# A change to a kernel

A Trainium2 kernel in raw Bass. Each change is traced through the code before it is run; then its result is given, and at the end why.

## The inputs

From the reference program:

~~~python
kernel_name = 'mk_adaln_ffn_d1_seqx_r2_e0f863'
~~~

The reference program's inputs, by name, type and shape:

~~~text
x: float32 [16, 512, 512]
itok_B_0_2: int32 [16]
L0_cond_W1: float32 [512, 128]
L0_cond_b1: float32 [128]
L0_cond_v: float32 [128]
L0_ffn_ln_gamma: float32 [512]
L0_ffn_ln_beta: float32 [512]
L0_ffn_fc1_q: int32 [512, 2048]
L0_ffn_fc1_scales: float32 [4, 2048]
L0_ffn_fc1_bias: float32 [2048]
L0_ffn_fc2_q: int32 [2048, 512]
L0_ffn_fc2_scales: float32 [16, 512]
L0_ffn_fc2_bias: float32 [512]
~~~

## The kernel

This version passes the check below.

~~~python
from contextlib import ExitStack
import concourse.bass as bass
from concourse import mybir
ALU = mybir.AluOpType
ACT = mybir.ActivationFunctionType
AX_X = mybir.AxisListType.X
F32 = mybir.dt.float32
F32R = mybir.dt.float32r
I32 = mybir.dt.int32
P = 128
Q = 32
NEG = -1e30
EPS = 1e-5
def build(nc, x, itok, cond_w, cond_b, cond_v, gamma, beta, fc1_q, fc1_s, fc1_b, fc2_q, fc2_s, fc2_b, out):
    B, S, D = x.shape
    F = fc1_q.shape[1]
    NJ = S // P
    ND = D // P
    NF = F // P
    NG = NF // ND
    assert cond_w.shape == [D, P] or tuple(cond_w.shape) == (D, P)
    assert S == 512 and D == 512 and NJ == 4 and ND == 4 and NF == 16 and B % 2 == 0
    SLOT = 514
    POOL_CONSTS = 25
    A_STEPS = 62
    with ExitStack() as ctx:
        def sb(name, shape, dt=F32):
            return ctx.enter_context(nc.sbuf_tensor(name, shape, dt))
        def sem(name):
            return ctx.enter_context(nc.semaphore(name))
        with ExitStack() as raw:
            q1, s1, q2, s2 = (raw.enter_context(nc.sbuf_tensor(name, shape, dt)) for name, shape, dt in (
                ("fc1_codes", [P, ND, F], I32), ("fc1_scaled", [P, ND, F], F32),
                ("fc2_codes", [P, NF, D], I32), ("fc2_scaled", [P, NF, D], F32)))
        w1_hi = sb("w1_hi", [P, ND, F], F32R)
        w1_lo = sb("w1_lo", [P, ND, F], F32R)
        w2_hi = sb("w2_hi", [P, NF, D], F32R)
        w2_lo = sb("w2_lo", [P, NF, D], F32R)
        wc_hi = sb("wc_hi", [P, ND, P], F32R)
        wc_lo = sb("wc_lo", [P, ND, P], F32R)
        hT_hi = sb("hT_hi", [P, ND, S], F32R)
        hT_lo = sb("hT_lo", [P, ND, S], F32R)
        xt = [sb(f"x{p}", [P, NJ, D]) for p in range(2)]
        scratch = sb("scratch", [P, NJ * SLOT])
        xs_hi = sb("xs_hi", [P, D], F32R)
        xs_lo = sb("xs_lo", [P, D], F32R)
        with ExitStack() as shared:
            h_f = [shared.enter_context(nc.sbuf_tensor(f"h_f{i}", [P, S], F32)) for i in range(2)]
        part_hi = sb("part_hi", [P, S], F32R)
        part_lo = sb("part_lo", [P, S], F32R)
        coef = sb("coef", [P, S], F32R)
        u_rows = sb("u_rows", [P, D], F32R)
        u_sums = sb("u_sums", [P, P], F32R)
        e_cols = sb("e_cols", [P, NJ, P], F32R)
        y_f = [sb(f"y_f{i}", [P, S]) for i in range(2)]
        y_hi = [sb(f"y_hi{i}", [P, S], F32R) for i in range(2)]
        y_lo = [sb(f"y_lo{i}", [P, S], F32R) for i in range(2)]
        b2h = sb("b2h", [P, D])
        ident = sb("ident", [P, P])
        v_bc = sb("v_bc", [P, P])
        sgn = sb("sgn", [P, P])
        sgn_blk = sb("sgn_blk", [P, NJ])
        pen_sel = sb("pen_sel", [P, NJ])
        pen_own = sb("pen_own", [P, NJ])
        ones = sb("ones", [P, P], F32R)
        b1c = sb("b1c", [P, 1])
        v_col = sb("v_col", [P, 1])
        gam = sb("gam", [P, ND])
        bet = sb("bet", [P, ND])
        b1 = sb("b1", [P, NF])
        tok_i = sb("tok_i", [P, B], I32)
        tok = sb("tok", [P, B])
        is0 = sb("is0", [P, B])
        is1 = sb("is1", [P, B])
        row_i = sb("row_i", [P, NJ], I32)
        row_f = sb("row_f", [P, NJ])
        row_a = sb("row_a", [P, NJ])
        row_b = sb("row_b", [P, NJ])
        par = sb("par", [P, B, 8])
        cur = sb("cur", [P, 8])
        pen_p = sb("pen_p", [P, P])
        columns4 = sb("columns4", [P, 13 * NJ])
        taken = iter(range(13))
        def small():
            k = next(taken)
            return columns4[:, k * NJ:(k + 1) * NJ]
        pen_c = small()
        blk_max = small()
        s_col = small()
        e_arg = small()
        e_f = small()
        m_sel = small()
        m_col = sb("m_col", [P, 1])
        dcnt = small()
        e_tot = sb("e_tot", [Q, 2])
        c_row = small()
        stats = sb("stats", [P, NJ, 6])
        mv = sb("mv", [P, NJ, 2])
        ve = small()
        nt = small()
        rs_i = small()
        rstd = [small() for _ in range(2)]
        th = scratch[:, 0:S]
        sc_row = scratch[:, SLOT:SLOT + S]
        fwd = scratch[:, 2 * SLOT:2 * SLOT + S + 1]
        bwd = scratch[:, 3 * SLOT:3 * SLOT + S + 1]
        p_f = scratch[:, 2 * SLOT:2 * SLOT + S]
        c_f = scratch[:, 3 * SLOT:3 * SLOT + S]
        u_part = scratch[0:Q, SLOT:SLOT + S]
        u_f = scratch[0:Q, 2 * SLOT:2 * SLOT + S]
        pooled = [scratch[:, J * SLOT:J * SLOT + D] for J in range(NJ)]
        wc_f = scratch[:, SLOT:SLOT + ND * P]
        def by_block(ap):
            return ap.rearrange("p (j n) -> p j n", j=NJ)
        def f32(ap):
            return ap.bitcast(F32)
        def bank(name):
            return ctx.enter_context(nc.psum_tensor(name, [P, 512], F32))
        z_ps = [bank(f"z_ps{r}") for r in range(NJ)]
        y_ps = [bank(f"y_ps{i}") for i in range(2)]
        a_ps = [bank(f"a_ps{i}") for i in range(2)]
        cond_in = sem("cond_in")
        const_in = sem("const_in")
        tok_in = sem("tok_in")
        bias_in = sem("bias_in")
        x_in = [[sem(f"x_in{p}_{J}") for J in range(NJ)] for p in range(2)]
        stored = [sem(f"stored{J}") for J in range(NJ)]
        pool_const = sem("pool_const")
        dve_const = sem("dve_const")
        dve_step = sem("dve_step")
        cond_ready = sem("cond_ready")
        w_in = [sem(f"w_in{g}") for g in range(2 * ND)]
        codes_f = sem("codes_f")
        w_unit = [sem(f"w_unit{g}") for g in range(2 * ND)]
        xt_tr = sem("xt_tr")
        xt_hi = sem("xt_hi")
        xt_ready = sem("xt_ready")
        at_done = sem("at_done")
        tanh_done = sem("tanh_done")
        sc_mm = sem("sc_mm")
        sc_ready = sem("sc_ready")
        args_ready = sem("args_ready")
        exp_done = sem("exp_done")
        e_ready = sem("e_ready")
        pc_ready = sem("pc_ready")
        xs_ready = sem("xs_ready")
        xs_used = sem("xs_used")
        usum_done = sem("usum_done")
        usum_ready = sem("usum_ready")
        dsum_done = sem("dsum_done")
        c_ready = sem("c_ready")
        u_moved = sem("u_moved")
        u_ready = sem("u_ready")
        pz_done = sem("pz_done")
        pooled_done = sem("pooled_done")
        res_added = sem("res_added")
        bias_added = sem("bias_added")
        h_ready = sem("h_ready")
        h_tr = sem("h_tr")
        h_affine = sem("h_affine")
        hT_hi_done = sem("hT_hi_done")
        hT_done = sem("hT_done")
        fc1_done = sem("fc1_done")
        silu_done = sem("silu_done")
        yhi_done = sem("yhi_done")
        split_done = sem("split_done")
        fc2_done = sem("fc2_done")
        final_done = sem("final_done")
        last_rows = sem("last_rows")
        LAST = 2 * NF - 4
        PE_PLAN = {3: [("T", 0)], 4: [("AT", 0), ("T", 1)], 5: [("AT", 1), ("T", 2)], 6: [("AT", 2), ("T", 3)],
                   7: [("AT", 3)], 8: [("SC", 0)], 14: [("U", 0), ("USUM", 0)], 16: [("U", 1)], 17: [("U", 2), ("DSUM", 0)],
                   18: [("U", 3)], 20: [("PZ", 0)], 21: [("PZ", 1)], 22: [("PZ", 2)], 23: [("PZ", 3)]}
        ACT_PLAN = {3: [("XT", 0)], 4: [("XT", 1)], 5: [("XT", 2)], 6: [("XT", 3)], 7: [("TANH", 0)],
                    8: [("SC", 0)], 12: [("EXP", 0)], 18: [("U", 0)], 20: [("PZ", 0)], 21: [("PZ", 1)],
                    22: [("PZ", 2)], 23: [("PZ", 3)]}
        DVE_PLAN = {3: [("XT", 0)], 4: [("XT", 1)], 5: [("XT", 2)], 6: [("XT", 3)], 7: [("PAR", 0)],
                    8: [("SCAN", 0)], 9: [("COLS", 0)], 10: [("ROWMAX", 0)], 11: [("ARGS", 0), ("XS", 0)],
                    12: [("E", 0)], 13: [("PC", 0)], 14: [("USUM", 0)], 15: [("XS", 1)], 16: [("XS", 2)],
                    17: [("XS", 3), ("DSUM", 0)], 18: [("U", 0), ("XS", 4)], 20: [("XS", 5), ("LN", 0)],
                    21: [("XS", 6), ("LN", 1)], 22: [("XS", 7), ("LN", 2)], 23: [("LN", 3)], 24: [("RSTD", 0)],
                    25: [("H", 0)]}
        PE_FIRST = [("T", 0), ("T", 1), ("AT", 0), ("T", 2), ("AT", 1), ("T", 3), ("AT", 2), ("AT", 3), ("SC", 0),
                    ("U", 0), ("U", 1), ("U", 2), ("U", 3), ("USUM", 0), ("DSUM", 0),
                    ("PZ", 0), ("PZ", 1), ("PZ", 2), ("PZ", 3)]
        ACT_FIRST = [("XT", 0), ("XT", 1), ("XT", 2), ("XT", 3), ("TANH", 0), ("C", 0), ("SC", 0), ("C", 1), ("H", 0),
                     ("C", 2), ("H", 1), ("EXP", 0), ("C", 3), ("H", 2), ("U", 0), ("H", 3), ("C", 4), ("PZ", 0), ("PZ", 1),
                     ("PZ", 2), ("PZ", 3)]
        DVE_FIRST = [("XT", 0), ("XT", 1), ("XS", 0), ("XT", 2), ("XS", 1), ("XT", 3), ("XS", 2), ("PAR", 0),
                     ("SCAN", 0), ("COLS", 0), ("ROWMAX", 0), ("ARGS", 0), ("XS", 3), ("E", 0), ("PC", 0),
                     ("USUM", 0), ("U", 0), ("L", 0), ("DSUM", 0), ("L", 1), ("LN", 0), ("LN", 1), ("LN", 2), ("LN", 3),
                     ("RSTD", 0), ("H", 0), ("L", 3)]
        POOL_FIRST = [("D", 0), ("D", 1), ("D", 2), ("D", 3), ("L", 2)]
        DVE_LATE = {0: [("D", 5)], 1: [("L", 5)], 2: [("D", 6)], 4: [("L", 6)], 5: [("D", 7)], 20: [("L", 7)]}
        ACT_LATE = {0: [("H", 5)], 3: [("H", 6)], 8: [("H", 7)]}
        def is_first(a):
            return isinstance(a, int) and a == 0
        def is_last(b):
            return isinstance(b, int) and b == B - 1
        def xs_buffers(a, n):
            return (hT_hi[:, n, :], hT_lo[:, n, :]) if is_first(a) else (xs_hi[:], xs_lo[:])
        def xs_count(a, n):
            return n if is_first(a) else a * 8 - 4 + n
        def xt_buffers(a, s):
            if is_first(a) and s % 2:
                return y_ps[0], y_hi[0], y_lo[0]
            return a_ps[0], part_hi, part_lo
        def xt_behind(a):
            return 2 if is_first(a) else 1
        def w_lo_part(engine, e, g):
            _, wf, hi, lo = w_views(g)
            e.wait_ge(w_unit[g], 2)
            if g < ND:
                engine.tensor_tensor(lo, wf, f32(hi), ALU.subtract).then_inc(w_unit[g], 1)
            else:
                engine.scalar_tensor_tensor(lo, wf, 0.5, f32(hi), ALU.mult, ALU.subtract).then_inc(w_unit[g], 1)
        def w_views(g):
            if g < ND:
                return q1[:, g, :], s1[:, g, :], w1_hi[:, g, :], w1_lo[:, g, :]
            rows = slice((g - ND) * NG, (g - ND + 1) * NG)
            return tuple(t[:, rows, :].rearrange("p k d -> p (k d)") for t in (q2, s2, w2_hi, w2_lo))
        block = ctx.enter_context(nc.Block())
        @block.sync
        def _(sp):
            x_dram = x.rearrange("b (j p) d -> (b j) p d", p=P)
            out_dram = out.rearrange("b (j p) d -> (b j) p d", p=P)
            def load_x(a, p):
                for J in range(NJ):
                    sp.dma_start(xt[p][:, J, :], x_dram[bass.ds(a * NJ + J, 1), :, :].rearrange("a p d -> p (a d)")).then_inc(x_in[p][J], 16)
            def store(b, p, J):
                sp.wait_ge(final_done, b * NJ + (J + 1))
                sp.dma_start(out_dram[bass.ds(b * NJ + J, 1), :, :].rearrange("a p d -> p (a d)"), xt[p][:, J, :]).then_inc(stored[J], 16)
            sp.dma_start(tok_i[:], itok.rearrange("(o d) -> o d", o=1).to_broadcast([P, B])).then_inc(tok_in, 16)
            sp.dma_start(wc_f.rearrange("p (c a) -> p c a", c=ND), cond_w.rearrange("(c p) a -> p c a", p=P)).then_inc(cond_in, 16)
            load_x(0, 0)
            sp.dma_start(v_col[:], cond_v.rearrange("(p o) -> p o", o=1)).then_inc(cond_in, 16)
            sp.dma_start(b1c[:], cond_b.rearrange("(p o) -> p o", o=1)).then_inc(cond_in, 16)
            sp.dma_start(gam[:], gamma.rearrange("(c p) -> p c", p=P), allow_slow_non_contiguous=True).then_inc(const_in, 16)
            sp.dma_start(bet[:], beta.rearrange("(c p) -> p c", p=P), allow_slow_non_contiguous=True).then_inc(const_in, 16)
            sp.dma_start(b1[:], fc1_b.rearrange("(c p) -> p c", p=P), allow_slow_non_contiguous=True).then_inc(const_in, 16)
            sp.dma_start(b2h[:], fc2_b.rearrange("(o d) -> o d", o=1).to_broadcast([P, D])).then_inc(bias_in, 16)
            for c in range(ND):
                sp.dma_start(q1[:, c, :], fc1_q[c * P:(c + 1) * P, :]).then_inc(w_in[c], 16)
                sp.dma_start(s1[:, c, :], fc1_s[c:c + 1, :].to_broadcast([P, F])).then_inc(w_in[c], 16)
            for g in range(ND):
                rows = slice(g * NG, (g + 1) * NG)
                sp.dma_start(q2[:, rows, :], fc2_q[g * NG * P:(g + 1) * NG * P, :].rearrange("(k p) d -> p k d", p=P)).then_inc(w_in[ND + g], 16)
                sp.dma_start(s2[:, rows, :], fc2_s[rows, :].rearrange("(o k) d -> o k d", o=1).to_broadcast([P, NG, D])).then_inc(w_in[ND + g], 16)
            load_x(1, 1)
            def turn(b, p):
                for J in range(NJ):
                    store(b - 1, p, J)
                for J in range(NJ):
                    sp.wait_ge(stored[J], b * 16)
                    sp.dma_start(xt[p][:, J, :], x_dram[bass.ds((b + 1) * NJ + J, 1), :, :].rearrange("a p d -> p (a d)")).then_inc(x_in[p][J], 16)
            with sp.Fori(0, B // 2 - 1) as i:
                turn(i * 2 + 1, 0)
                turn(i * 2 + 2, 1)
            for b in (B - 2, B - 1):
                for J in range(NJ):
                    store(b, b % 2, J)
            for J in range(NJ):
                sp.wait_ge(stored[J], 16 * B)
        @block.gpsimd
        def _(pool):
            done = [0]
            def link(ins):
                done[0] += 1
                ins.then_inc(pool_const, 1)
                pool.wait_ge(pool_const, done[0])
            link(nc.gpsimd.memset(ident[:], 0.0))
            link(nc.gpsimd.affine_select(out=ident[:], in_=ident[:], compare_op=ALU.not_equal, fill=1.0, base=0,
                                         pattern=[[-1, P]], channel_multiplier=1))
            link(nc.gpsimd.iota(row_i[:], pattern=[[P, NJ]], base=0, channel_multiplier=1))
            link(nc.gpsimd.memset(sgn[:], 0.0))
            link(nc.gpsimd.affine_select(out=sgn[:], in_=sgn[:], compare_op=ALU.is_ge, fill=1.0, base=0,
                                         pattern=[[-1, P]], channel_multiplier=1))
            link(nc.gpsimd.affine_select(out=sgn[:], in_=sgn[:], compare_op=ALU.is_ge, fill=-1.0, base=0,
                                         pattern=[[1, P]], channel_multiplier=-1))
            link(nc.gpsimd.memset(sgn_blk[:], 0.0))
            link(nc.gpsimd.memset(pen_sel[:], 0.0))
            link(nc.gpsimd.memset(pen_own[:], 0.0))
            for q in range(4):
                rows = slice(32 * q, 32 * q + 32)
                link(nc.gpsimd.affine_select(out=sgn_blk[rows, :], in_=sgn_blk[rows, :], compare_op=ALU.is_ge,
                                             fill=1.0, base=0, pattern=[[-1, NJ]], channel_multiplier=1))
                link(nc.gpsimd.affine_select(out=sgn_blk[rows, :], in_=sgn_blk[rows, :], compare_op=ALU.is_ge,
                                             fill=-1.0, base=0, pattern=[[1, NJ]], channel_multiplier=-1))
                link(nc.gpsimd.affine_select(out=pen_sel[rows, :], in_=pen_sel[rows, :], compare_op=ALU.is_equal,
                                             fill=NEG, base=0, pattern=[[1, NJ]], channel_multiplier=-1))
                link(nc.gpsimd.affine_select(out=pen_own[rows, :], in_=pen_own[rows, :], compare_op=ALU.not_equal,
                                             fill=NEG, base=0, pattern=[[1, NJ]], channel_multiplier=-1))
            assert done[0] == POOL_CONSTS
            def residual(a, p, J):
                pool.wait_ge(pooled_done, a * NJ + (J + 1))
                nc.gpsimd.tensor_tensor(xt[p][:, J, :], xt[p][:, J, :], pooled[J], ALU.add).then_inc(res_added, 1)
            def bias(a, p, J):
                pool.wait_ge(res_added, a * NJ + (J + 1))
                nc.gpsimd.tensor_tensor(xt[p][:, J, :], xt[p][:, J, :], b2h[:], ALU.add).then_inc(bias_added, 1)
            def stage_a(a, p):
                for J in range(NJ):
                    residual(a, p, J)
                if is_first(a):
                    scale_codes(ND)
                for J in range(NJ):
                    bias(a, p, J)
            pool.wait_ge(bias_in, 16)
            link(nc.gpsimd.tensor_scalar(b2h[:], b2h[:], 0.5, None, ALU.mult))
            def scale_codes(g):
                q, sc, _, _ = w_views(g)
                pool.wait_ge(codes_f, g + 1)
                nc.gpsimd.tensor_tensor(sc, q.bitcast(F32), sc, ALU.mult).then_inc(w_unit[g], 1)
            for name, g in POOL_FIRST:
                if name == "D":
                    scale_codes(g)
                else:
                    w_lo_part(nc.gpsimd, pool, g)
            stage_a(0, 0)
            with pool.Fori(0, B // 2 - 1) as i:
                stage_a(i * 2 + 1, 1)
                stage_a(i * 2 + 2, 0)
            stage_a(B - 1, 1)
        @block.scalar
        def _(act):
            def copy(o, i):
                return nc.scalar.activation(o, i, ACT.Copy)
            def xt_hi_part(a, s):
                act.wait_ge(xt_tr, a * NJ + (s + 1))
                if s >= xt_behind(a):
                    act.wait_ge(at_done, a * NJ + (s + 1 - xt_behind(a)))
                bank, hi, _ = xt_buffers(a, s)
                copy(hi[:], bank[:]).then_inc(xt_hi, 1)
            def tanh(a, _):
                if is_first(a):
                    act.wait_ge(cond_in, 16 * 3)
                act.wait_ge(at_done, a * NJ + NJ)
                nc.scalar.activation(th, a_ps[1][:], ACT.Tanh, bias=b1c[:, 0:1]).then_inc(tanh_done, 1)
            def scores(a, _):
                act.wait_ge(sc_mm, a + 1)
                copy(sc_row, a_ps[0][:]).then_inc(sc_ready, 1)
            def exps(a, _):
                act.wait_ge(args_ready, a + 1)
                nc.scalar.activation(e_f[:], e_arg[:], ACT.Exp).then_inc(exp_done, 1)
                nc.scalar.activation(c_f, c_f, ACT.Exp, bias=m_col[:, 0:1]).then_inc(exp_done, 1)
                for J in range(NJ):
                    blk = p_f[:, J * P:(J + 1) * P]
                    nc.scalar.activation(blk, blk, ACT.Exp, bias=s_col[:, J:J + 1]).then_inc(exp_done, 1)
            def move_u(a, _):
                act.wait_ge(xs_used, xs_count(a, NJ))
                copy(u_part, a_ps[0][Q:2 * Q, :]).then_inc(u_moved, 1)
            def pool_rows(a, J):
                if J == 0:
                    act.wait_ge(c_ready, a + 1)
                act.wait_ge(pz_done, a * NJ + (J + 1))
                nc.scalar.activation(pooled[J], a_ps[J % 2][:], ACT.Copy, scale=c_row[:, J:J + 1]).then_inc(pooled_done, 1)
            def h_scaled(a, c):
                act.wait_ge(h_tr, a * ND + (c + 1))
                if c >= 2:
                    act.wait_ge(hT_done, a * ND + (c - 1))
                nc.scalar.activation(h_f[c % 2][:], a_ps[c % 2][:], ACT.Identity, bias=bet[:, c:c + 1],
                                     scale=gam[:, c:c + 1]).then_inc(h_affine, 1)
            steps = {"XT": xt_hi_part, "TANH": tanh, "SC": scores, "EXP": exps, "U": move_u, "PZ": pool_rows}
            def silu(b, k):
                act.wait_ge(fc1_done, b * NF + (k + 1))
                if k >= 2 or not is_first(b):
                    act.wait_ge(split_done, b * NF + (k - 1))
                nc.scalar.activation(y_f[k % 2][:], y_ps[k % 2][:], ACT.Silu, bias=b1[:, k:k + 1]).then_inc(silu_done, 1)
            def float_codes(g):
                q = w_views(g)[0]
                act.wait_ge(w_in[g], 32)
                nc.scalar.activation(q.bitcast(F32), q, ACT.Copy, bias=-128.0).then_inc(codes_f, 1)
            def w_hi_part(g):
                _, wf, hi, _ = w_views(g)
                act.wait_ge(w_unit[g], 1)
                nc.scalar.activation(hi, wf, ACT.Copy, scale=1.0 if g < ND else 0.5).then_inc(w_unit[g], 1)
            def ffn(b, with_a, first=False):
                for k in range(2):
                    if first:
                        silu(b, k)
                    else:
                        act.wait_ge(fc1_done, b * NF + (k + 1))
                        act.wait_ge(split_done, b * NF + (k - 1))
                        nc.scalar.activation(y_f[k % 2][:], y_ps[k % 2][:], ACT.Silu,
                                             bias=b1[:, k:k + 1]).then_inc(silu_done, 1)
                for h in range(LAST):
                    if h % 2 == 0:
                        silu(b, h // 2 + 2)
                    if first:
                        for _, g in ACT_LATE.get(h, []):
                            w_hi_part(g)
                    if with_a:
                        for name, n in ACT_PLAN.get(h, []):
                            steps[name](b + 1, n)
                if with_a:
                    for c in range(ND):
                        h_scaled(b + 1, c)
            for name, n in ACT_FIRST:
                if name == "H":
                    w_hi_part(n)
                elif name == "C":
                    float_codes(n)
                else:
                    steps[name](0, n)
            act.wait_ge(const_in, 16 * 3)
            for c in range(ND):
                h_scaled(0, c)
            w_hi_part(ND)
            ffn(0, True, True)
            ffn(1, True)
            with act.Fori(1, B // 2 - 1) as i:
                ffn(i * 2, True)
                ffn(i * 2 + 1, True)
            ffn(B - 2, True)
            ffn(B - 1, False)
        @block.vector
        def _(dve):
            v = nc.vector
            done = [0]
            def link(ins):
                done[0] += 1
                ins.then_inc(dve_const, 1)
                dve.wait_ge(dve_const, done[0])
            link(v.memset(f32(e_cols[:]), 0.0))
            link(v.memset(f32(u_rows[3 * Q:, :]), 0.0))
            link(v.memset(f32(u_sums[3 * Q:, :]), 0.0))
            link(v.memset(f32(ones[:]), 1.0))
            dve.wait_ge(tok_in, 16)
            link(v.tensor_copy(tok[:], tok_i[:]))
            link(v.tensor_scalar(is0[:], tok[:], 0.0, None, ALU.is_equal))
            link(v.tensor_scalar(is1[:], tok[:], 1.0, None, ALU.is_equal))
            link(v.tensor_tensor(par[:, :, 0], is1[:], is0[:], ALU.subtract))
            link(v.tensor_scalar(par[:, :, 1], tok[:], 0.0, NEG, ALU.not_equal, ALU.mult))
            link(v.tensor_scalar(par[:, :, 2], tok[:], 1.0, NEG, ALU.not_equal, ALU.mult))
            link(v.tensor_scalar(par[:, :, 3], par[:, :, 0], 0.0, NEG, ALU.not_equal, ALU.mult))
            dve.wait_ge(pool_const, 3)
            link(v.tensor_copy(row_f[:], row_i[:]))
            link(v.tensor_scalar(row_a[:], row_f[:], float(S - 2), None, ALU.subtract))
            link(v.tensor_scalar(row_b[:], row_f[:], -1.0, 1.0, ALU.mult, ALU.add))
            for J in range(NJ):
                cnt = par[:, :, 4 + J]
                link(v.tensor_scalar(cnt, is0[:], row_a[:, J:J + 1], float(S - 1), ALU.mult, ALU.add))
                link(v.scalar_tensor_tensor(cnt, is1[:], row_b[:, J:J + 1], cnt, ALU.mult, ALU.add))
            dve.wait_ge(cond_in, 16 * 3)
            link(v.tensor_copy(v_bc[:], v_col[:, 0:1].to_broadcast([P, P])))
            wc_flat = [t[:].rearrange("p c a -> p (c a)") for t in (wc_hi, wc_lo)]
            link(v.tensor_copy(wc_flat[0], wc_f))
            v.tensor_tensor(wc_flat[1], wc_f, f32(wc_flat[0]), ALU.subtract).then_inc(cond_ready, 1)
            class Chain:
                def __init__(self, a):
                    self.base, self.n = (0 if is_first(a) else a * A_STEPS - 4), 0
                def count(self, ins):
                    self.n += 1
                    ins.then_inc(dve_step, 1)
                def wait(self):
                    dve.wait_ge(dve_step, self.base + self.n)
                def __call__(self, ins):
                    self.count(ins)
                    self.wait()
            def xt_lo_part(a, s, p, ch):
                dve.wait_ge(xt_hi, a * NJ + (s + 1))
                bank, hi, lo = xt_buffers(a, s)
                v.tensor_tensor(lo[:], bank[:], f32(hi[:]), ALU.subtract).then_inc(xt_ready, 1)
            def split_x(a, n, p, ch):
                if n < NJ:
                    dve.wait_ge(x_in[p][n], a * 8 + (16 - 8 * p))
                if not is_first(a):
                    dve.wait_ge(xs_used, xs_count(a, n))
                hi, lo = xs_buffers(a, n)
                ch(v.tensor_copy(hi, xt[p][:, n % NJ, :]))
                v.tensor_tensor(lo, xt[p][:, n % NJ, :], f32(hi), ALU.subtract).then_inc(xs_ready, 1)
            def params(a, _, p, ch):
                if is_first(a):
                    dve.wait_ge(pool_const, POOL_CONSTS)
                flat = par[:].rearrange("p b k -> p (b k)")
                ch(v.tensor_copy(cur[:], flat[:, bass.ds(a * 8, 8)]))
                ch(v.tensor_scalar(pen_p[:], sgn[:], cur[:, 0:1], NEG, ALU.is_equal, ALU.mult))
                ch(v.tensor_scalar(pen_c[:], sgn_blk[:], cur[:, 0:1], NEG, ALU.is_equal, ALU.mult))
                ch(v.tensor_tensor(pen_c[:], pen_c[:], pen_own[:], ALU.min))
            def scans(a, _, p, ch):
                dve.wait_ge(sc_ready, a + 1)
                ch(v.memset(fwd[:, 0:1], NEG))
                ch(v.memset(bwd[:, S:S + 1], NEG))
                ch(v.tensor_tensor_scan(fwd[:, 1:S + 1], sc_row, sc_row, NEG, ALU.max, ALU.max))
                ch(v.tensor_tensor_scan(bwd[:, 0:S][:, ::-1], sc_row[:, ::-1], sc_row[:, ::-1], NEG, ALU.max, ALU.max))
            def columns(a, _, p, ch):
                ch(v.tensor_reduce(blk_max[:], by_block(sc_row), AX_X, ALU.max))
                ch(v.tensor_tensor(by_block(th), by_block(sc_row), ident[:].rearrange("p (o n) -> p o n", o=1).to_broadcast([P, NJ, P]), ALU.mult))
                ch(v.tensor_reduce(s_col[:], by_block(th), AX_X, ALU.add))
                ch(v.tensor_tensor(e_arg[:], s_col[:], blk_max[:], ALU.subtract))
                ch(v.tensor_tensor(m_sel[:], blk_max[:], pen_sel[:], ALU.add))
                ch(v.tensor_reduce(m_col[:], m_sel[:], AX_X, ALU.max))
            def row_max(a, _, p, ch):
                ch(v.tensor_tensor(th, fwd[:, 0:S], bwd[:, 1:S + 1], ALU.max))
                ch(v.tensor_scalar(sc_row, fwd[:, 1:S + 1], cur[:, 1:2], None, ALU.add))
                ch(v.scalar_tensor_tensor(sc_row, bwd[:, 0:S], cur[:, 2:3], sc_row, ALU.add, ALU.max))
                ch(v.scalar_tensor_tensor(sc_row, th, cur[:, 3:4], sc_row, ALU.add, ALU.max))
            def exp_args(a, _, p, ch):
                ch(v.tensor_tensor(by_block(p_f), pen_p[:].rearrange("p (o n) -> p o n", o=1).to_broadcast([P, NJ, P]), by_block(sc_row), ALU.subtract))
                v.tensor_tensor(by_block(c_f), pen_c[:].rearrange("p (n o) -> p n o", o=1).to_broadcast([P, NJ, P]), by_block(sc_row),
                                ALU.subtract).then_inc(args_ready, 1)
            def split_e(a, _, p, ch):
                dve.wait_ge(exp_done, a * 6 + 1)
                flat = e_cols[:].rearrange("p l m -> p (l m)")
                def diag(q):
                    return flat[:, Q * q:Q * q + (NJ - 1) * (P + 1) + 1:P + 1]
                ch(v.tensor_copy(diag(0), e_f[:]))
                v.tensor_tensor(diag(1), e_f[:], f32(diag(0)), ALU.subtract).then_inc(e_ready, 1)
            def split_pc(a, _, p, ch):
                dve.wait_ge(exp_done, a * 6 + 6)
                ch(v.tensor_copy(part_hi[:], p_f))
                ch(v.tensor_tensor(part_lo[:], p_f, f32(part_hi[:]), ALU.subtract))
                ch(v.tensor_copy(coef[:], c_f))
                v.tensor_tensor(coef[2 * Q:, :], c_f[2 * Q:, :], f32(coef[2 * Q:, :]), ALU.subtract).then_inc(pc_ready, 1)
            def split_usum(a, _, p, ch):
                dve.wait_ge(usum_done, a + 1)
                ch(v.tensor_copy(e_tot[:], a_ps[1][Q:2 * Q, 0:2]))
                ch(v.tensor_tensor(e_tot[:], a_ps[1][0:Q, 0:2], e_tot[:], ALU.add))
                e_row = e_tot[:, 0:1].to_broadcast([Q, P])
                ch(v.tensor_copy(u_sums[0:Q, :], e_row))
                ch.count(v.tensor_copy(u_sums[2 * Q:3 * Q, :], e_row))
                v.tensor_tensor(u_sums[Q:2 * Q, :], e_row, f32(u_sums[0:Q, :]), ALU.subtract).then_inc(usum_ready, 1)
            def row_scale(a, _, p, ch):
                dve.wait_ge(dsum_done, a + 1)
                ch(v.tensor_tensor(by_block(th), by_block(a_ps[1][:]), ident[:].rearrange("p (o n) -> p o n", o=1).to_broadcast([P, NJ, P]), ALU.mult))
                ch(v.tensor_reduce(dcnt[:], by_block(th), AX_X, ALU.add))
                ch(v.tensor_tensor(dcnt[:], dcnt[:], cur[:, 4:4 + NJ], ALU.mult))
                v.reciprocal(c_row[:], dcnt[:]).then_inc(c_ready, 1)
            def split_u(a, _, p, ch):
                dve.wait_ge(u_moved, a + 1)
                ch(v.tensor_tensor(u_f, a_ps[0][0:Q, :], u_part, ALU.add))
                ch(v.tensor_copy(u_rows[0:Q, :], u_f))
                ch.count(v.tensor_copy(u_rows[2 * Q:3 * Q, :], u_f))
                v.tensor_tensor(u_rows[Q:2 * Q, :], u_f, f32(u_rows[0:Q, :]), ALU.subtract).then_inc(u_ready, 1)
            def row_stats(a, J, p, ch):
                dve.wait_ge(pooled_done, a * NJ + (J + 1))
                ch(v.bn_stats(stats[:, J, :], pooled[J]))
            def row_rstd(a, _, p, ch):
                ch.count(v.memset(ve[:], EPS))
                for J in range(NJ):
                    ch.count(v.bn_aggr(mv[:, J, :], stats[:, J, :]))
                ch.wait()
                ch(v.tensor_tensor(ve[:], mv[:, :, 1], ve[:], ALU.add))
                ch(v.tensor_scalar(rs_i[:].bitcast(I32), ve[:].bitcast(I32), 1, None, ALU.logical_shift_right))
                ch(v.tensor_scalar(rstd[0][:].bitcast(I32), rs_i[:].bitcast(I32), -1.0, float(0x5f3759df), ALU.mult, ALU.add))
                for n in range(3):
                    y, new = rstd[n % 2], rstd[(n + 1) % 2]
                    ch(v.tensor_tensor(nt[:], y[:], y[:], ALU.mult))
                    ch(v.scalar_tensor_tensor(nt[:], nt[:], -0.5, ve[:], ALU.mult, ALU.mult))
                    ch(v.scalar_tensor_tensor(new[:], nt[:], 1.5, y[:], ALU.add, ALU.mult))
            def normalise(a, _, p, ch):
                for J in range(NJ):
                    dve.wait_ge(res_added, a * NJ + (J + 1))
                    v.tensor_scalar(pooled[J], pooled[J], mv[:, J, 0:1], rstd[1][:, J:J + 1], ALU.subtract,
                                    ALU.mult).then_inc(h_ready, 1)
            def split_h(a, c):
                dve.wait_ge(h_affine, a * ND + (c + 1))
                if c == 0 and not is_first(a):
                    dve.wait_ge(fc1_done, a * NF)
                f = h_f[c % 2][:]
                v.tensor_copy(hT_hi[:, c, :], f).then_inc(hT_hi_done, 1)
                dve.wait_ge(hT_hi_done, a * ND + (c + 1))
                v.tensor_tensor(hT_lo[:, c, :], f, f32(hT_hi[:, c, :]), ALU.subtract).then_inc(hT_done, 1)
            steps = {"XT": xt_lo_part, "PAR": params, "SCAN": scans, "COLS": columns, "ROWMAX": row_max,
                     "ARGS": exp_args, "E": split_e, "PC": split_pc, "USUM": split_usum, "DSUM": row_scale,
                     "XS": split_x, "U": split_u, "LN": row_stats, "RSTD": row_rstd, "H": normalise}
            def dequantise(g):
                q, sc, _, _ = w_views(g)
                dve.wait_ge(w_in[g], 32)
                v.scalar_tensor_tensor(sc, q, -128.0, sc, ALU.add, ALU.mult).then_inc(w_unit[g], 1)
            def split_y(b, k):
                dve.wait_ge(silu_done, b * NF + (k + 1))
                if k >= 2 or not is_first(b):
                    dve.wait_ge(fc2_done, b * NF + (k - 1))
                v.tensor_copy(y_hi[k % 2][:], y_f[k % 2][:]).then_inc(yhi_done, 1)
                dve.wait_ge(yhi_done, b * NF + (k + 1))
                v.tensor_tensor(y_lo[k % 2][:], y_f[k % 2][:], f32(y_hi[k % 2][:]), ALU.subtract).then_inc(split_done, 1)
            def finish(b, p):
                if not is_last(b):
                    dve.wait_ge(fc2_done, b * NF + NF)
                for r in range(NJ):
                    if is_last(b):
                        dve.wait_ge(last_rows, r + 1)
                    dve.wait_ge(bias_added, b * NJ + (r + 1))
                    v.tensor_tensor(xt[p][:, r, :], z_ps[r][:], xt[p][:, r, :], ALU.add).then_inc(final_done, 1)
            def ffn(b, p, with_a, first=False):
                ch = Chain(b + 1)
                split_y(b, 0)
                for h in range(2 * NF - 3):
                    if h % 2 == 0:
                        split_y(b, h // 2 + 1)
                    if first:
                        for name, g in DVE_LATE.get(h, []):
                            if name == "D":
                                dequantise(g)
                            else:
                                w_lo_part(v, dve, g)
                    if with_a:
                        for name, n in DVE_PLAN.get(h, []):
                            steps[name](b + 1, n, 1 - p, ch)
                if with_a:
                    assert ch.n == A_STEPS, ch.n
                    for c in range(ND):
                        split_h(b + 1, c)
                finish(b, p)
            ch = Chain(0)
            for name, n in DVE_FIRST:
                if name == "L":
                    w_lo_part(v, dve, n)
                else:
                    steps[name](0, n, 0, ch)
            for c in range(ND):
                split_h(0, c)
            w_lo_part(v, dve, ND)
            ffn(0, 0, True, True)
            ffn(1, 1, True)
            with dve.Fori(1, B // 2 - 1) as i:
                ffn(i * 2, 0, True)
                ffn(i * 2 + 1, 1, True)
            ffn(B - 2, 0, True)
            ffn(B - 1, 1, False)
        @block.tensor
        def _(pe):
            mm = nc.tensor.matmul
            def transpose_x(a, s, p):
                if s == 0:
                    for J in range(NJ):
                        pe.wait_ge(x_in[p][J], a * 8 + (16 - 8 * p))
                if s >= xt_behind(a):
                    pe.wait_ge(xt_ready, a * NJ + (s + 1 - xt_behind(a)))
                bank = xt_buffers(a, s)[0]
                for J in range(NJ):
                    last = nc.tensor.transpose(bank[:, J * P:(J + 1) * P], xt[p][:, J, s * P:(s + 1) * P], ident[:])
                last.then_inc(xt_tr, 1)
            def project(a, s, p):
                pe.wait_ge(xt_ready, a * NJ + (s + 1))
                if s == 0 and is_first(a):
                    pe.wait_ge(cond_ready, 1)
                o = a_ps[1][:]
                _, hi, lo = xt_buffers(a, s)
                mm(o, wc_hi[:, s, :], hi[:], start=(s == 0), stop=False)
                mm(o, wc_hi[:, s, :], lo[:], start=False, stop=False)
                mm(o, wc_lo[:, s, :], hi[:], start=False, stop=(s == ND - 1)).then_inc(at_done, 1)
            def scores(a, _, p):
                pe.wait_ge(tanh_done, a + 1)
                mm(a_ps[0][:], v_bc[:], th, start=True, stop=True).then_inc(sc_mm, 1)
            def u_sum(a, L, p):
                if L == 0:
                    pe.wait_ge(e_ready, a + 1)
                pe.wait_ge(xs_ready, xs_count(a, L + 1))
                hi, lo = xs_buffers(a, L)
                mm(a_ps[0][:], e_cols[:, L, :], hi, start=(L == 0), stop=False)
                mm(a_ps[0][:], e_cols[:, L, :], lo, start=False, stop=(L == NJ - 1)).then_inc(xs_used, 1)
            def e_sums(a, _, p):
                for L in range(NJ):
                    last = mm(a_ps[1][:, 0:2], e_cols[:, L, :], ones[:, 0:2], start=(L == 0), stop=(L == NJ - 1))
                last.then_inc(usum_done, 1)
            def p_sums(a, _, p):
                pe.wait_ge(pc_ready, a + 1)
                pe.wait_ge(usum_ready, a + 1)
                mm(a_ps[1][:], ones[:], part_hi[:], start=True, stop=False)
                mm(a_ps[1][:], ones[:], part_lo[:], start=False, stop=False)
                mm(a_ps[1][:], u_sums[:], coef[:], start=False, stop=True).then_inc(dsum_done, 1)
            def pool_block(a, J, p):
                o, cols = a_ps[J % 2][:], slice(J * P, (J + 1) * P)
                if J == 0:
                    pe.wait_ge(u_ready, a + 1)
                elif J == 1:
                    pe.wait_ge(c_ready, a + 1)
                else:
                    pe.wait_ge(pooled_done, a * NJ + (J - 1))
                if not is_first(a):
                    pe.wait_ge(xs_ready, xs_count(a, NJ + J + 1))
                hi, lo = xs_buffers(a, J)
                mm(o, part_hi[:, cols], hi, start=True, stop=False)
                mm(o, part_hi[:, cols], lo, start=False, stop=False)
                last = mm(o, part_lo[:, cols], hi, start=False, stop=False)
                if not is_first(a):
                    last.then_inc(xs_used, 1)
                mm(o, coef[:, cols], u_rows[:], start=False, stop=True).then_inc(pz_done, 1)
            def transpose_h(a, c):
                if c == 0:
                    pe.wait_ge(h_ready, a * NJ + NJ)
                if c >= 2:
                    pe.wait_ge(h_affine, a * ND + (c - 1))
                for J in range(NJ):
                    last = nc.tensor.transpose(a_ps[c % 2][:, J * P:(J + 1) * P], pooled[J][:, c * P:(c + 1) * P], ident[:])
                last.then_inc(h_tr, 1)
            steps = {"T": transpose_x, "AT": project, "SC": scores, "U": u_sum, "USUM": e_sums, "DSUM": p_sums,
                     "PZ": pool_block}
            def fc1(b, k):
                if k >= 2 or not is_first(b):
                    pe.wait_ge(silu_done, b * NF + (k - 1))
                o, cols = y_ps[k % 2][:], slice(k * P, (k + 1) * P)
                for c in range(ND):
                    if k == 0:
                        pe.wait_ge(hT_done, b * ND + (c + 1))
                        if is_first(b):
                            pe.wait_ge(w_unit[c], 3)
                    mm(o, w1_hi[:, c, cols], hT_hi[:, c, :], start=(c == 0), stop=False)
                    mm(o, w1_hi[:, c, cols], hT_lo[:, c, :], start=False, stop=False)
                    last = mm(o, w1_lo[:, c, cols], hT_hi[:, c, :], start=False, stop=(c == ND - 1))
                last.then_inc(fc1_done, 1)
            def fc2(b, k):
                if is_first(b) and k % NG == 0:
                    pe.wait_ge(w_unit[ND + k // NG], 3)
                pe.wait_ge(split_done, b * NF + (k + 1))
                if k == 0 and not is_first(b):
                    pe.wait_ge(final_done, b * NJ)
                for r in range(NJ):
                    rows = slice(r * P, (r + 1) * P)
                    mm(z_ps[r][:], y_hi[k % 2][:, rows], w2_hi[:, k, :], start=(k == 0), stop=False)
                    mm(z_ps[r][:], y_hi[k % 2][:, rows], w2_lo[:, k, :], start=False, stop=False)
                    last = mm(z_ps[r][:], y_lo[k % 2][:, rows], w2_hi[:, k, :], start=False, stop=(k == NF - 1))
                    if is_last(b) and k == NF - 1:
                        last.then_inc(last_rows, 1)
                if not (is_last(b) and k == NF - 1):
                    last.then_inc(fc2_done, 1)
            def ffn(b, p, with_a):
                for h in range(LAST):
                    if h % 2 == 0:
                        fc1(b, h // 2 + 2)
                    else:
                        fc2(b, h // 2)
                    if with_a:
                        for name, n in PE_PLAN.get(h, []):
                            steps[name](b + 1, n, 1 - p)
                if with_a:
                    transpose_h(b + 1, 0)
                    transpose_h(b + 1, 1)
                fc2(b, NF - 2)
                if with_a:
                    transpose_h(b + 1, 2)
                    transpose_h(b + 1, 3)
                fc2(b, NF - 1)
                if with_a:
                    fc1(b + 1, 0)
                    fc1(b + 1, 1)
            pe.wait_ge(pool_const, 2)
            for name, n in PE_FIRST:
                steps[name](0, n, 0)
            for c in range(ND):
                transpose_h(0, c)
            fc1(0, 0)
            fc1(0, 1)
            ffn(0, 0, True)
            ffn(1, 1, True)
            with pe.Fori(1, B // 2 - 1) as i:
                ffn(i * 2, 0, True)
                ffn(i * 2 + 1, 1, True)
            ffn(B - 2, 0, True)
            ffn(B - 1, 1, False)
_INS = ['x', 'itok_B_0_2', 'L0_cond_W1', 'L0_cond_b1', 'L0_cond_v', 'L0_ffn_ln_gamma', 'L0_ffn_ln_beta',
        'L0_ffn_fc1_q', 'L0_ffn_fc1_scales', 'L0_ffn_fc1_bias', 'L0_ffn_fc2_q', 'L0_ffn_fc2_scales',
        'L0_ffn_fc2_bias']
def kernel(**inputs):
    import numpy as _np
    import concourse.bacc as _bacc
    from concourse import mybir as _mybir
    from concourse.bass_utils import run_bass_kernel_spmd as _run
    nc = _bacc.Bacc("TRN2", target_bir_lowering=False, num_devices=1)
    arrays, args = {}, []
    for name in _INS:
        a = _np.ascontiguousarray(inputs[name])
        arrays[f"in_{name}_dram"] = a
        args.append(nc.dram_tensor(f"in_{name}_dram", a.shape, _mybir.dt.from_np(a.dtype), kind="ExternalInput").ap())
    shape = arrays["in_x_dram"].shape
    args.append(nc.dram_tensor("out_0_dram", shape, _mybir.dt.float32, kind="ExternalOutput").ap())
    build(nc, *args)
    r = _run(nc, [arrays], core_ids=[0])
    return r.results[0]["out_0_dram"]
~~~

## The check

Each version is built for the chip and then run in the instruction-level simulator with its race detector on. The run must end, and the outputs must be finite and agree with the reference within bounds. A version can fail by a data race, a semaphore race, a deadlock, NaN or inf, wrong values, a read of memory that it has not written, or a refusal by the build. The simulator fills memory that was never written with NaN and refuses most reads of bytes that still belong to an earlier tile. The race detector takes semaphore waits and drains, with what follows from them, as order. Queue order serves between TensorE's matmuls and transposes, except in the row-tile case below; on another engine it does not order a compute instruction's write after an earlier compute instruction's read, whatever the distance. It also counts as data races, when nothing orders them, two engines on one PSUM bank and 32-partition quadrant, reads included; two matmuls from different row tiles of one tiling mode into one bank and quadrant; and two Pool instructions in which different Q7 cores both read or both write the same 16 partitions, the cores being counted from each operand's start partition. A wait on an engine's compute instruction covers its earlier compute instructions. Most reads of SBUF or PSUM bytes last written under another tensor's name are refused, padding included.

## Change 1, to the kernel above

~~~diff
--- before.py
+++ after.py
@@ -181,18 +181,18 @@
                     21: [("XS", 6), ("LN", 1)], 22: [("XS", 7), ("LN", 2)], 23: [("LN", 3)], 24: [("RSTD", 0)],
                     25: [("H", 0)]}
         PE_FIRST = [("T", 0), ("T", 1), ("AT", 0), ("T", 2), ("AT", 1), ("T", 3), ("AT", 2), ("AT", 3), ("SC", 0),
-                    ("U", 0), ("U", 1), ("U", 2), ("U", 3), ("USUM", 0), ("DSUM", 0),
+                    ("USUM", 0), ("U", 0), ("U", 1), ("U", 2), ("U", 3), ("DSUM", 0),
                     ("PZ", 0), ("PZ", 1), ("PZ", 2), ("PZ", 3)]
         ACT_FIRST = [("XT", 0), ("XT", 1), ("XT", 2), ("XT", 3), ("TANH", 0), ("C", 0), ("SC", 0), ("C", 1), ("H", 0),
-                     ("C", 2), ("H", 1), ("EXP", 0), ("C", 3), ("H", 2), ("U", 0), ("H", 3), ("C", 4), ("PZ", 0), ("PZ", 1),
+                     ("C", 2), ("EXP", 0), ("H", 1), ("U", 0), ("C", 3), ("H", 2), ("H", 3), ("C", 4), ("PZ", 0), ("PZ", 1),
                      ("PZ", 2), ("PZ", 3)]
-        DVE_FIRST = [("XT", 0), ("XT", 1), ("XS", 0), ("XT", 2), ("XS", 1), ("XT", 3), ("XS", 2), ("PAR", 0),
-                     ("SCAN", 0), ("COLS", 0), ("ROWMAX", 0), ("ARGS", 0), ("XS", 3), ("E", 0), ("PC", 0),
-                     ("USUM", 0), ("U", 0), ("L", 0), ("DSUM", 0), ("L", 1), ("LN", 0), ("LN", 1), ("LN", 2), ("LN", 3),
+        DVE_FIRST = [("XT", 0), ("XT", 1), ("XS", 0), ("XT", 2), ("XS", 1), ("XT", 3), ("XS", 2), ("PAR", 0), ("XS", 3),
+                     ("SCAN", 0), ("COLS", 0), ("ROWMAX", 0), ("ARGS", 0), ("L", 0), ("E", 0), ("PC", 0),
+                     ("USUM", 0), ("U", 0), ("DSUM", 0), ("L", 1), ("LN", 0), ("LN", 1), ("LN", 2), ("LN", 3),
                      ("RSTD", 0), ("H", 0), ("L", 3)]
         POOL_FIRST = [("D", 0), ("D", 1), ("D", 2), ("D", 3), ("L", 2)]
-        DVE_LATE = {0: [("D", 5)], 1: [("L", 5)], 2: [("D", 6)], 4: [("L", 6)], 5: [("D", 7)], 20: [("L", 7)]}
-        ACT_LATE = {0: [("H", 5)], 3: [("H", 6)], 8: [("H", 7)]}
+        DVE_LATE = {0: [("D", 5)], 1: [("D", 6)], 2: [("L", 5)], 7: [("L", 6)], 13: [("D", 7)], 20: [("L", 7)]}
+        ACT_LATE = {0: [("H", 5)], 2: [("H", 6)], 15: [("H", 7)]}
         def is_first(a):
             return isinstance(a, int) and a == 0
         def is_last(b):
@@ -651,6 +651,7 @@
                 mm(a_ps[0][:], e_cols[:, L, :], hi, start=(L == 0), stop=False)
                 mm(a_ps[0][:], e_cols[:, L, :], lo, start=False, stop=(L == NJ - 1)).then_inc(xs_used, 1)
             def e_sums(a, _, p):
+                pe.wait_ge(e_ready, a + 1)
                 for L in range(NJ):
                     last = mm(a_ps[1][:, 0:2], e_cols[:, L, :], ones[:, 0:2], start=(L == 0), stop=(L == NJ - 1))
                 last.then_inc(usum_done, 1)
~~~

### Trace

1. The diff, hunk by hunk.
   - `PE_FIRST`: `USUM` moves ahead of `U` 0..3 for a=0. Touches `a_ps[1][:, 0:2]`, `a_ps[0]`, `usum_done`, `xs_used`.
   - `ACT_FIRST`: `EXP` moves ahead of `H 1`, and `U` ahead of `C 3` and `H 2`. Touches `exp_done`, `u_moved`, `codes_f`, `w_unit[1..3]`, `u_part`.
   - `DVE_FIRST`: `XS 3` moves ahead of `SCAN`, and `L 0` sits between `ARGS` and `E`. Touches `hT_hi/lo[:, 3, :]`, `xs_ready`, `dve_step`, `w1_lo[:, 0, :]`.
   - `DVE_LATE`: D6 at h=1, L5 at 2, L6 at 7, D7 at 13. `ACT_LATE`: H6 at 2, H7 at 15. Touches `w_unit[5..7]`, `q2/s2/w2_hi/w2_lo`.
   - `e_sums`: adds `pe.wait_ge(e_ready, a + 1)` for every a.

2. Is `e_sums(0)` safe ahead of `u_sum(0, 0)`? It reads `e_cols`, written by `split_e`. `u_sum` held the only `e_ready` wait, at L == 0, and now runs later. The added line waits `e_ready >= 1`, and DVE increments it on `diag(1)` after `diag(0)` was waited through `ch`. `ones` was linked long before. The readers are covered.

3. Can `e_sums(0)` write bank `a_ps[1]` while somebody reads it? The earlier reader is Tanh on ACT. PE `scores` waits `tanh_done >= 1` first. The next reader is `split_usum` after `usum_done >= 1`, and `p_sums` rewrites the bank only after `usum_ready >= 1`. Between them PE writes `a_ps[0]`, another bank, so DVE reading `a_ps[1]` does not collide.

4. `a_ps[0]` under `u_sum`: its reader was ACT `copy(sc_row, a_ps[0][:])`. `sc_ready` goes to DVE `scans`, then `ARGS`, EXP, `e_ready`. PE has waited `e_ready`, so the write follows the read. The accumulation groups use separate banks: start at L=0 in each, and `p_sums` opens `a_ps[1]` anew. Closed.

5. ACT order: C0, SC, C1, H0, C2, EXP, H1, U, C3, H2, H3, C4. `codes_f` still counts g=0,1,2,3,4 in order, so Pool's `codes_f >= g + 1` means the same group. H1 needs `w_unit[1] >= 1`, from Pool D1 after `codes_f >= 2`: C1 is earlier. H2 needs D2 (C2 earlier). H3 needs D3, which needs `codes_f >= 4`, and C3 is earlier.

6. Does a ring form? DVE L0 waits `w_unit[0] >= 2`: Pool D0 plus ACT H0, and H0 precedes EXP on ACT and needs only C0 and Pool. So L0 completes, and E waits `exp_done >= 1`, which ACT gives after `args_ready >= 1`, incremented before L0. ACT U waits `xs_used >= 4`: PE USUM, U 0..3 need `e_ready` 1 and `xs_ready` 1..4. All four XS precede SCAN on DVE. Pool L2 waits H2, behind C3, and nothing ahead of H2 needs L2. DVE L1 needs H1, already ahead. ACT PZ needs `c_ready` from DVE DSUM, which follows `split_u` (`u_moved` from ACT U). The graph has no cycle.

7. Earlier `move_u` writes `u_part`, which lies on `sc_row`. The last readers of `sc_row` are the two operations of `exp_args`; the first was waited by `ch`, and the second increments `args_ready`, which ACT waited for in `exps`. A wait on an engine's compute instruction covers its earlier compute instructions. The bytes read later as `u_part` are rewritten by this copy, and `u_f` on `p_f` is written by DVE after `split_pc` finished its `ch`-waited reads. Closed.

8. `XS 3` moved: it waits `x_in[0][3] >= 16`, writes `hT_hi/lo[:, 3, :]`, and increments `xs_ready` fourth as before. `ch` counts its one step wherever it sits. For a=0 the total stays 58 = 62 − 4, and the base for a=1 is 58. The subtraction left without a wait is covered by SCAN's first `ch` memset.

9. New DVE neighbours. ARGS' last subtract, then L0: separate buffers. L0, then `ch(copy diag(0))`: separate, and the wait covers L0. `split_u`'s last subtract and counted copy are followed by DSUM's `ch` write of `th`. Earlier DVE reads of `th` were waited by `ch`, and PE's read of it came before `sc_mm`. Nothing overlaps. The Trainium skill's page on VectorE warns that program order does not make a same-engine read after write safe. Here each dependent pair still has its own wait.

10. Weight aliasing: the freed `raw` tensors are 32 KiB each, so `w1_hi` falls on `q1`, `w1_lo` on `s1`, `w2_hi` on `q2` and `w2_lo` on `s2`, row for row. For any g the order is D (reads q, writes sc, count 1), H (waits 1, overwrites q, count 2), L (waits 2, overwrites sc in place, count 3). Moving positions does not change this per-g order, and neighbouring groups are disjoint slices. `w_unit[5]` gets 1 from DVE, 2 from ACT, 3 from DVE; no two increments compete.

11. Late positions, first trips. DVE h=0: split_y(0), split_y(1), D5. h=1: D6. h=2: split_y(2), then L5, needing H5 at ACT h=0, after silu(2) which needs `split_done >= 1`. ACT h=2: silu(3), needing `split_done >= 2` from split_y(1), then H6, needing D6 at DVE h=1. split_y(2) needs `fc2_done >= 1`, from fc2(0) with `w_unit[4] >= 3`; H4 and L4 run before `ffn`, and Pool D4 after its residuals. No dependence turns back.

12. Middle and last trips. L6 at DVE 7 needs H6 at ACT 2. fc2(4) at PE h=9 needs L5, and fc2(8) at 17 needs L6. D7 at DVE 13 follows split_y(7), which needs silu(7) (ACT h=10) and fc2(5) (PE h=11). H7 at ACT 15 follows silu(9), which needs split_y(7) (DVE 12), and EXP at 12 (`args_ready` from DVE 11). L7 at DVE 20 needs H7. fc2(12) at PE h=25 needs L7. DVE reaching 20 needs PE and ACT only up to 20, and PE does not wait for `w_unit[7]` before 25. Could D7 coming after E but before `split_pc` block? It waits only for `w_in[7] >= 32`, a DMA.

13. The added wait in the runtime loop: for a in `ffn`, `u_sum(a, 0)` has waited the same `e_ready >= a + 1` just before. It is a repeat, with the same register form as `tanh_done, a + 1`.

14. Weighing: no fault is found. The riskiest new access is `e_sums(0)` reading `e_cols` and writing `a_ps[1]` ahead of `u_sum`; it is closed by `pe.wait_ge(e_ready, a + 1)`, with `tanh_done` waited earlier. The forecast is a pass.

Verdict before the run: it passes the check (chance of passing: 95 in 100).

### Result

The version passed the check.

## Why change 1 passed

A near version failed with a data race:

~~~text
RaceCondition: Single-core race (core 0)
WRITE(e_cols) without proper synchronization with prior op READ(e_cols) which is PE instruction #30, but this WRITE is only synchronized with PE instructions through #29.
Prior Instruction I-3295 :  PE Matmult out=[dt.float32@a_ps1_set:[[512, 128], [1, 2]]] in=[dt.float32r@ones_set:[[128, 128], [1, 2]], dt.float32r@e_cols_set:[[512, 128], [1, 128]]] start_tensor_calc=True stop_tensor_calc=False tile_size=(128, 128) tile_position=(0, 0) 
Current Instruction I-1263 : DVE TensorCopy wait:S[exp_done]>=1 out=[dt.float32r@e_cols_set:[[512, 128], [129, 4]]] in=[dt.float32@columns4_set+16:[[52, 128], [1, 4]]]  update:S[dve_step]++1
~~~

From that version to this one:

~~~diff
--- before.py
+++ after.py
@@ -652,4 +652,5 @@
                 mm(a_ps[0][:], e_cols[:, L, :], lo, start=False, stop=(L == NJ - 1)).then_inc(xs_used, 1)
             def e_sums(a, _, p):
+                pe.wait_ge(e_ready, a + 1)
                 for L in range(NJ):
                     last = mm(a_ps[1][:, 0:2], e_cols[:, L, :], ones[:, 0:2], start=(L == 0), stop=(L == NJ - 1))
~~~

The riskiest move is `("USUM", 0)` ahead of `("U", 0)` in `PE_FIRST`. Before the change, `u_sum` held the only PE wait on `e_ready`, at L == 0, and `e_sums` relied on running after it. Now `pe.wait_ge(e_ready, a + 1)` inside `e_sums` keeps its reads of `e_cols` behind `split_e`, whose `diag(1)` subtract increments `e_ready`.

The near version lacks only that line. Its message pairs PE #30, the first `e_sums` matmul (out `a_ps1`, weights `e_cols`), with the DVE copy into `diag(0)` that waits `exp_done >= 1`. The count agrees: 16 transposes, 12 projection matmuls and 1 score matmul make 29. The DVE write is ordered only after the score matmul, through `sc_mm`, `sc_ready`, `args_ready` and `exp_done`, so #30 was free to read before or during the write.

Read early, `e_cols` would likely hold its memset zeros and spoil the normalising sum (not run).

The deciding rule comes from the check and the message: accesses by two engines to the same bytes, at least one of them a write, need a semaphore order. The code supplies it. Bank `a_ps[1]` is separately safe, because `scores` waits `tanh_done` before `e_sums` writes there.

The other moves hold because every scaling, high and low step of a weight group still waits on its `codes_f`, `w_in` or `w_unit` count (the DVE's `dequantise` waits on `w_in`), and the moved `EXP`, `U` and `XS` steps keep their own waits on `args_ready`, `xs_used` and `x_in`.

The trace in hindsight. The forecast was right. Step 2 decided it: it found that `u_sum` alone had held the `e_ready` wait and that the added line replaces it, which is exactly the line the near version lacks. Recounted: 58 = 62 − 4 chain steps for a=0; raw tensors of 32 KiB each; fc2(4), fc2(8) and fc2(12) at PE h=9, 17 and 25; split_y(7) at DVE h=12; silu(9) at ACT h=14. The pass settles, for the simulator, the doubts about a ring in steps 6, 11 and 12 and about aliasing in step 10. Behaviour on a chip was not run.

To carry over. When a step moves ahead of the neighbour on its queue that held a shared wait, check that the moved step waits on the producer's semaphore itself, and recheck the ring of waits for each reordered list.
